# A change to a kernel

A Trainium2 kernel in raw Bass. Each change is traced through the code before it is run; then its result is given, and at the end why.

## The inputs

From the reference program:

~~~python
kernel_name = 'mk_vit_tower_postln_d1_tok_img256_r4_6442ec'
~~~

The reference program's inputs, by name, type and shape:

~~~text
x: float32 [32, 1, 224, 224]
L0_tok_W: float32 [64, 49]
L0_tok_b: float32 [64]
L0_tok_pos: float32 [1, 1024, 64]
L0_attn_Wq: float32 [64, 64]
L0_attn_bq: float32 [64]
L0_attn_Wk: float32 [64, 64]
L0_attn_bk: float32 [64]
L0_attn_Wv: float32 [64, 64]
L0_attn_bv: float32 [64]
L0_attn_Wo: float32 [64, 64]
L0_attn_bo: float32 [64]
L0_ffn_gate_w: float32 [64, 8]
L0_ffn_gate_b: float32 [8]
L0_ffn_w1: float32 [8, 64, 256]
L0_ffn_b1: float32 [8, 256]
L0_ffn_w2: float32 [8, 256, 64]
L0_ffn_b2: float32 [8, 64]
~~~

## The kernel

This version passes the check below. Parts that the changes do not touch are left out, as marked.

~~~python
from contextlib import ExitStack
import numpy as np
import concourse.bass as bass
from concourse import mybir
F32 = mybir.dt.float32
F32R = mybir.dt.float32r
BF16 = mybir.dt.bfloat16
U32 = mybir.dt.uint32
ALU = mybir.AluOpType
ACT = mybir.ActivationFunctionType
AX = mybir.AxisListType
NB = 32
S = 1024
D = 64
PATCH = 49
P = 128
NT = S // P
T = NB * S
E = 8
FF = 256
CAP = -(-5 * T // (4 * E))
SLOTS = E * CAP
EPS = 1e-5
FAR = float(1 << 20)
FMAX = 3.4028235e38
# ... lines 26 to 40 stand in the diff
        def sb(name, shape, dt=F32):
            return ctx.enter_context(nc.sbuf_tensor(name, shape, dt))
        def ps(name, shape):
            return ctx.enter_context(nc.psum_tensor(name, shape, F32))
        def sem(name):
            return ctx.enter_context(nc.semaphore(name))
        c_id = sb("c_id", [P, P])
        c_centre = sb("c_centre", [D, D])
        c_strict = sb("c_strict", [P, P])
        c_sum = sb("c_sum", [P, 1])
        c_desc = sb("c_desc", [P, E])
# ... lines 52 to 79 stand in the diff
        sK = [sb(f"sK{i}", [P, S], F32R) for i in range(2)]
        mR = [sb(f"mR{i}", [P, S], F32R) for i in range(2)]
        sR = [sb(f"sR{i}", [P, S], F32R) for i in range(2)]
# ... lines 83 to 97 stand in the diff
        vr = sb("vr", [P, NT])
        rstd = sb("rstd", [P, NT])
        rst2 = sb("rst2", [P, NT])
        lg = sb("lg", [P, NT, E])
# ... lines 102 to 117 left out
        rows = sb("rows", [P, 2, NT, ROW])
        o0 = sb("o0", [P, 2, NT, D])
# ... lines 120 to 140 left out
        p_misc = ps("p_misc", [P, 2, HALF])
        p_sm = ps("p_sm", [P, 2, HALF])
        p_st = ps("p_st", [P, 2, HALF])
        p_u = ps("p_u", [P, 2, HALF])
        def flat(t):
            return t[:, :, :].rearrange("p a b -> p (a b)")
        def tiles(t, w):
            return t[:, :, 0:4 * w].rearrange("p a (t c) -> p a t c", c=w)
        def four(ap):
            return ap.rearrange("p (a t) c -> p a t c", a=2)
        def per_token(ap, n):
            return ap.unsqueeze(2).broadcast_to([P, NT, n])
        def per_column(ap, n):
            return ap.unsqueeze(1).broadcast_to([P, NT, n])
        slots_c = slots.rearrange("(c p j) w -> c p j w", p=P, j=NT)
        slots_i = slots.rearrange("(k p a) w -> k p (a w)", p=P, a=20)
        out_rows = out.rearrange("b s d -> (b s) d")
# ... lines 158 to 164 stand in the diff
        init_stored = sem("init_stored")
        o0_stored = [sem(f"o0_stored{i}") for i in range(2)]
        scattered = [sem(f"scattered{i}") for i in range(2)]
        const_set = sem("const_set")
# ... lines 169 to 183 stand in the diff
        shift_ready = sem("shift_ready")
        st_done = sem("st_done")
        exp_done = sem("exp_done")
        pv_done = sem("pv_done")
# ... lines 188 to 190 left out
        t_ready = sem("t_ready")
        tail_g = sem("tail_g")
        uc_ready = sem("uc_ready")
        sq_ready = sem("sq_ready")
# ... lines 195 to 202 left out
        o0_ready = sem("o0_ready")
# ... lines 204 to 216 left out
        b_o_ready = sem("b_o_ready")
        b_scattered = [sem(f"b_scattered{i}") for i in range(2)]
        set_link = sem("set_link")
# ... lines 220 to 226 stand in the diff
            def has(b):
                return lambda k: 0 <= b + k < NB
            for b in range(-2, 3):
                step(b, b % 2, has(b))
            with eng.Fori(0, (NB - 8) // 2) as i:
                step(2 * i + 3, 1, has(3))
                step(2 * i + 4, 0, has(3))
            for b in range(NB - 5, NB + 2):
                step(b, b % 2, has(b))
        def after(eng, s, value):
            if not isinstance(value, int) or value > 0:
                eng.wait_ge(s, value)
        def wait_apart(eng, s, value):
            if not isinstance(value, int):
                value = eng.lower_val(value)
                eng.wait_ge(w_loaded, 16 * NW)
            if not isinstance(value, int) or value > 0:
                eng.wait_ge(s, value)
        def run_pairs(eng, step):
            step(0, True, False)
            with eng.Fori(1, E // 2 - 1) as i:
                step(i, False, False)
            step(E // 2 - 1, False, True)
        def chunk_in(i, m):
            return 16 * (2 * NCH // NIN) * i + 16 * (m // NIN) + 16
        block = ctx.enter_context(nc.Block())
        @block.sync
# ... lines 254 to 262 stand in the diff
                sp.dma_start(dst, src).then_inc(w_loaded, 16)
# ... lines 264 to 276 stand in the diff
                    if has(0):
                        sp.wait_ge(st_done, NT * b + NT)
                    for dst, src in ((mQ[par][0:D, :], hi[0:D, :]), (mQ[par][D:P, :], hi[0:D, :]),
# ... lines 280 to 285 stand in the diff
                sp.dma_start(b_w2[:, q, :, :], w2[e, :, :, :]).then_inc(e_loaded[q], 16)
                sp.dma_start(b_b2[:, q, :], b2[e, :, :]).then_inc(e_loaded[q], 16)
            def load_chunk(c, r):
                sp.dma_start(b_in[:, r, :, :], slots_c[c, :, :, :]).then_inc(c_loaded[r], 16)
            load_expert(0, 0)
            load_expert(1, 1)
            for p in range(2):
                sp.wait_ge(scattered[p], 16 * NT * NB // 2)
            for c in range(NIN):
                load_chunk(c, c)
            def pair(i, first, last):
                for m in range(2 * NCH):
                    if not (last and m + NIN >= 2 * NCH):
                        sp.wait_ge(b_o_ready, 2 * NCH * i + m + 1)
                        load_chunk(2 * NCH * i + m + NIN, m % NIN)
                    if not last and m % NCH == NCH - 1:
                        load_expert(2 * i + 2 + m // NCH, m // NCH)
            run_pairs(sp, pair)
            for p in range(2):
                sp.wait_ge(o0_stored[p], 16 * NB // 2)
                sp.wait_ge(b_scattered[p], 16 * NT * E * NCH // 2)
        @block.tensor
        def _(pe):
            pe.wait_ge(w_loaded, 16 * NW)
            pe.wait_ge(setup_v, 1)
            pe.matmul(p_misc[0:D, 0, 0:D], w_v[:, :], w_oTp[:, :], start=True, stop=True)
            pe.matmul(p_misc[0:D, 1, 0:E], c_centre[:, :], w_g[:, :], start=True, stop=True)
# ... lines 313 to 353 stand in the diff
                    after(pe, shift_ready, n)
                after(pe, max_done, NT * n + j)
                for a in range(2):
                    last = pe.matmul(p_sm[:, a, :], mQ[p][:, j * P:(j + 1) * P],
                                     sK[p][:, a * HALF:(a + 1) * HALF], start=True, stop=True)
                last.then_inc(sm_done, 1)
            def max_turn(n, p):
                wait_apart(pe, max_done, NT * n + NT)
                pe.transpose(p_sm[0:NT, 0, 0:P], mx[:, p, :], c_id[:, :]).then_inc(mt_done, 1)
            def scores(n, p, k):
                if k == 0:
                    pe.wait_ge(shift_ready, n + 1)
                after(pe, exp_done, NT * n + k)
                for a in range(2):
                    pe.matmul(p_st[:, a, :], sK[p][:, k * P:(k + 1) * P],
                              mQ[p][:, a * HALF:(a + 1) * HALF], start=True, stop=False)
                for a in range(2):
                    last = pe.matmul(p_st[:, a, :], sR[p][0:D + NT, k * P:(k + 1) * P],
                                     mR[p][0:D + NT, a * HALF:(a + 1) * HALF], start=False, stop=True)
# ... lines 373 to 379 stand in the diff
                    for k in (2 * r, 2 * r + 1):
                        c = D * (k % 2)
                        last = pe.matmul(p_u[c:c + D, a, :], vv[:, p, k, :],
# ... lines 383 to 394 stand in the diff
                                     uu[:, j * P:(j + 1) * P], w_j[:, :], start=True, stop=True)
                last.then_inc(turn_done, 1)
            def positions(n, v_next):
# ... lines 398 to 404 stand in the diff
                    pe.matmul(p_pos[:, j:NT, :], id16[:, :],
                              oh[:, j, :].unsqueeze(1).broadcast_to([P, NT - j, E]),
                              start=False, stop=False, skip_group_check=j > 0)
                pe.matmul(p_pos, strict16[:, :], per_column(ohs[:, :], E), start=False, stop=True)\
# ... lines 409 to 444 stand in the diff
                wait_apart(pe, c_loaded[r], chunk_in(i, m))
                wait_apart(pe, b_xT_ready, c)
                for j in range(NT):
                    last = pe.transpose(p_st[0:D, j // 4, (j % 4) * P:(j % 4 + 1) * P],
                                        b_in[:, r, j, 0:D], c_id[:, :])
                last.then_inc(b_t_done, 1)
            def hidden(c, q):
                pe.wait_ge(b_xT_ready, c + 1)
                for f in range(HB):
                    after(pe, b_relu, HB * c - HB + f + 1)
                    for a in range(2):
                        last = pe.matmul((p_sm, p_u)[f][:, a, :], b_w1[:, q, f * P:(f + 1) * P],
                                         b_xT[0:KA, a * HALF:(a + 1) * HALF], start=True, stop=True)
                    last.then_inc(b_h_done, 1)
            def pair(i, first, last):
                for m in range(2 * NCH):
# ... lines 461 to 464 left out
                    if not (last and m == 2 * NCH - 1):
                        rows_turn(i, m + 1)
                    pe.wait_ge(b_relu, HB * c + HB)
                    after(pe, b_y_read, c - 1)
# ... lines 469 to 472 left out
                    mm.then_inc(b_y_done, 1)
            rows_turn(0, 0)
# ... lines 475 to 498 stand in the diff
                act.activation(pT[k % 4][:, :], flat(p_st), ACT.Exp).then_inc(exp_done, 1)
            def u_copy(n):
                act.wait_ge(pv_done, 4 * n + 4)
                after(act, turn_done, n)
                act.activation(uu[:, :], flat(p_u), ACT.Copy).then_inc(u_ready, 1)
# ... lines 504 to 531 stand in the diff
                act.wait_ge(b_t_done, c + 1)
                after(act, b_h_done, HB * c)
                act.activation(b_xT[0:D, :], flat(p_st)[0:D, :], ACT.Copy).then_inc(b_xT_ready, 1)
            def variance(c):
                act.wait_ge(b_c_ready, c + 1)
                act.activation(b_sq[:, :, :], b_c[:, :, :], ACT.Square).then_inc(b_sq_ready, 1)
# ... lines 538 to 540 left out
            def pair(i, first, last):
                for m in range(2 * NCH):
                    c = 2 * NCH * i + m
                    after(act, b_y_done, c)
                    for f in range(HB):
                        act.wait_ge(b_h_done, HB * c + f + 1)
                        act.activation(b_h[:, f, :], flat((p_sm, p_u)[f]), ACT.Relu)\
                            .then_inc(b_relu, 1)
                    if not (last and m == 2 * NCH - 1):
# ... lines 550 to 553 left out
            xT_copy(0)
            run_pairs(act, pair)
# ... lines 556 to 576 stand in the diff
            dve.memset(b_big[:, 2, :], 0.0)
            dve.memset(acc[:, :], 0.0).then_inc(const_set, 1)
            dve.wait_ge(const_set, 1)
            dve.wait_ge(w_loaded, 16 * NW)
            dve.tensor_scalar(w_oTp[:, :], w_oT[:, :], w_oT[:, D - 1:D], None, ALU.subtract)\
                .then_inc(setup_v, 1)
# ... lines 583 to 615 stand in the diff
                    after(dve, mt_done, n - 1)
                dve.tensor_reduce(mx[:, p, j:j + 1], flat(p_sm), AX.X, ALU.max).then_inc(max_done, 1)
            def shift(n, p):
                dve.wait_ge(mt_done, n + 1)
                after(dve, st_done, NT * n - NT)
                dve.tensor_tensor(
                    mR[p][D:D + NT, :].rearrange("p (b c) -> p b c", c=P),
                    p_sm[0:NT, 0, 0:P].unsqueeze(1).broadcast_to([NT, NT, P]),
                    c_neg[:, :].unsqueeze(2).broadcast_to([NT, NT, P]), ALU.mult).then_inc(shift_ready, 1)
            TS = 3
            def attend(n, p):
                def step(i, ins):
# ... lines 628 to 642 stand in the diff
                dve.tensor_reduce(vs[:, :], sq[:, :, :], AX.X, ALU.add).then_inc(vs_ready, 1)
            def gate_step(n, i, ins):
                ins.then_inc(tail_g, 1)
# ... lines 646 to 652 stand in the diff
                gate_step(n, 3, dve.tensor_reduce(lm[:, :], lb[:, :, :], AX.X, ALU.max))
                after(dve, ex_ready, n)
                dve.tensor_tensor(ld[:, :, :], lb[:, :, :], per_token(lm[:, :], E), ALU.subtract)\
                    .then_inc(gap_ready, 1)
                dve.wait_ge(gap_ready, n + 1)
                gate_step(n, 4, dve.scalar_tensor_tensor(
                    out=pri[:, :, :], in0=ld[:, :, :], scalar=0.0, in1=per_column(c_desc[:, :], E),
                    op0=ALU.is_equal, op1=ALU.mult))
                gate_step(n, 5, dve.tensor_reduce(pm[:, :], pri[:, :, :], AX.X, ALU.max))
                gate_step(n, 6, dve.tensor_tensor(oh[:, :, :], pri[:, :, :], per_token(pm[:, :], E),
                                                  ALU.is_equal))
                with nc.allow_low_precision("counts up to 8"):
                    dve.tensor_reduce(ohs[:, :], oh[:, :, :].rearrange("p j e -> p e j"), AX.X, ALU.add)\
                        .then_inc(oh_ready, 1)
            def probability(n, p):
                dve.wait_ge(ex_ready, n + 1)
                gate_step(n, 7, dve.tensor_reduce(se[:, :], ex[:, :, :], AX.X, ALU.add))
                after(dve, scattered[p], of_parity(n - 2, p, 16 * NT) if not isinstance(n, int) or n >= 2
                      else 0)
                dve.reciprocal(rows[:, p, :, D], se[:, :]).then_inc(prob_ready, 1)
            def slot_index(n, p):
                dve.wait_ge(pos_done, n + 1)
                gate_step(n, 8, dve.tensor_scalar(far[:, :, :], p_pos, float(CAP), FAR,
                                                  ALU.is_gt, ALU.mult))
                dve.tensor_tensor(pa[:, :, :], p_pos, far[:, :, :], ALU.add).then_inc(pos_read, 1)
                dve.wait_ge(pos_read, n + 1)
                gate_step(n, 9, dve.tensor_tensor(pb[:, :, :], pa[:, :, :],
                                                  per_column(c_slot0[:, :], E), ALU.add))
                gate_step(n, 10, dve.tensor_tensor(pc[:, :, :], pb[:, :, :], oh[:, :, :], ALU.mult))
                gate_step(n, 11, dve.tensor_reduce(si[:, :], pc[:, :, :], AX.X, ALU.add))
                gate_step(n, 12, dve.tensor_copy(idx[:, p, :], si[:, :]))
                with nc.allow_low_precision("counts up to 256"):
                    gate_step(n, 13, dve.tensor_tensor(acc[:, :], acc[:, :], ohs[:, :], ALU.add))
            def step(b, par, has):
# ... lines 687 to 709 stand in the diff
                if has(1):
                    row_max(b + 1, q, 6)
                    row_max(b + 1, q, 7)
                if has(-1):
                    slot_index(b - 1, q)
            run_windows(dve, step)
            BS = 10
            def chunk(i, m):
# ... lines 718 to 720 left out
                def step(ins):
                    done[0] += 1
                    ins.then_inc(b_tail, 1)
                    wait_apart(dve, b_tail, BS * c + done[0])
# ... lines 725 to 727 left out
                dve.tensor_tensor(b_y[:, :, :], p_y[m % 2], per_column(b_b2[:, q, :], D), ALU.add)\
# ... lines 729 to 744 left out
                dve.tensor_reduce(b_vs[:, :], b_sq[:, :, :], AX.X, ALU.add).then_inc(b_vs_ready, 1)
# ... lines 746 to 749 left out
                step(dve.reciprocal(b_rs[:, :], b_sd[:, :]))
                dve.tensor_tensor(b_o[:, m % 2, :, :], b_c[:, :, :], per_token(b_rs[:, :], D), ALU.mult)\
                    .then_inc(b_o_ready, 1)
                assert done[0] == BS, done[0]
            def pair(i, first, last):
# ... lines 755 to 758 left out
        def _(pool):
# ... lines 760 to 764 left out
                pool.dma_start(slots_i[k, :, :], init[:, :, :].rearrange("p a w -> p (a w)"))\
                    .then_inc(init_stored, 16)
# ... lines 767 to 799 stand in the diff
                wait_apart(pool, o0_ready, n + 1)
                for j in range(NT):
                    pool.indirect_dma_start(slots, bass.IndirectOffsetOnAxis(ap=idx[:, p, j:j + 1], axis=0),
                                            rows[:, p, j, :], None, bounds_check=SLOTS - 1,
                                            oob_is_err=False).then_inc(scattered[p], 16)
            def step(b, par, has):
                if has(-2):
                    scatter(b - 2, par)
                if has(-1):
                    tail(b - 1, 1 - par)
            run_windows(pool, step)
            for p in range(2):
                pool.wait_ge(o0_stored[p], 16 * NB // 2)
            def pair(i, first, last):
                for m in range(2 * NCH):
                    wait_apart(pool, b_o_ready, 2 * NCH * i + m + 1)
                    for j in range(NT):
                        pool.indirect_dma_start(out_rows, bass.IndirectOffsetOnAxis(
# ... lines 818 to 824 stand in the diff
           L0_ffn_w2, L0_ffn_b2):
    import concourse.bacc as bacc
    from concourse.bass_utils import run_bass_kernel_spmd
    n = 32
    f = np.float32
    def columns(a):
        return a.reshape(*a.shape[:-1], P, NT).swapaxes(-1, -2).reshape(a.shape)
    patches = np.asarray(x).reshape(NB, n, 7, n, 7).transpose(0, 2, 4, 1, 3).reshape(NB, PATCH, S)
    wq, wk = np.asarray(L0_attn_Wq), np.asarray(L0_attn_Wk)
    up = np.concatenate([np.asarray(L0_ffn_w1), np.asarray(L0_ffn_b1)[:, None, :]], axis=1)
    down = np.asarray(L0_ffn_w2).reshape(E, HB, P, D).transpose(0, 2, 1, 3)
    sumcol = np.zeros((P, 1), f)
    sumcol[[D - 1, P - 1]] = 1
# ... lines 838 to 845 stand in the diff
        "wv": np.asarray(L0_attn_Wv),
# ... lines 847 to 853 stand in the diff
        "b2": np.broadcast_to(np.asarray(L0_ffn_b2)[:, None, :], (E, P, D)),
        "ident": np.eye(P, dtype=f),
        "centre": np.eye(D, dtype=f) - f(1 / D),
        "strict": np.triu(np.ones((P, P), f), 1),
        "sumcol": sumcol,
        "desc": np.broadcast_to(np.arange(E, 0, -1, dtype=f), (P, E)),
        "slot0": np.broadcast_to(np.arange(E, dtype=f) * CAP - 1, (P, E)),
        "tok0": np.arange(S, dtype=f).reshape(P, NT),
# ... lines 862 to 864 left out
    for name in _INS:
        a = np.ascontiguousarray(arrays[name])
        given[f"in_{name}"] = a
        args.append(nc.dram_tensor(f"in_{name}", a.shape, mybir.dt.from_np(a.dtype), kind="ExternalInput").ap())
    out = nc.dram_tensor("out_0", (NB, S, D), F32, kind="ExternalOutput").ap()
    build(nc, *args, out)
    r = run_bass_kernel_spmd(nc, [given], core_ids=[0])
    return r.results[0]["out_0"]
~~~

## The check

Each version is built for the chip and then run in the instruction-level simulator with its race detector on. The run must end, and the outputs must be finite and agree with the reference within bounds. A version can fail by a data race, a semaphore race, a deadlock, NaN or inf, wrong values, a read of memory that it has not written, or a refusal by the build. The simulator fills memory that was never written with NaN and refuses most reads of bytes that still belong to an earlier tile.

## Change 1, to the kernel above

~~~diff
--- before.py
+++ after.py
@@ -26,15 +26,16 @@
 ROW = D + 2
 KTOK = D + 1 + PATCH
 KA = D + 1
-NG = E + 1
-GV = D + NG + 2
-GT = D + NG + 1
+CG = D + E
+GH = CG + 2
+GP = D - 1 + GH
+GT = CG + 1
 HALF = 512
 CH = 1024
 NCH = CAP // CH
 NIN = 5
 HB = FF // P
-def build(nc, x, posT, tok_b, tok_wT, wqk, woT, wv, gw, bo_col, bv_col, bo_row, gb_row,
+def build(nc, x, posT, tok_bc, tok_w, wqk, woT, wv, gw, bo_col, bv_col, gb_row,
           w1, w2, b2, ident, centre, strict, sumcol, desc, slot0, tok0, out):
     slots = nc.dram_tensor("slots", (SLOTS, ROW), F32, kind="Internal").ap()
     with ExitStack() as ctx:
@@ -52,28 +53,27 @@
         c_slot0 = sb("c_slot0", [P, E])
         c_tok = sb("c_tok", [P, NT])
         c_gb = sb("c_gb", [P, E])
-        c_bo = sb("c_bo", [P, D])
         c_half = sb("c_half", [P, NT])
         c_neg = sb("c_neg", [E, E])
         id16 = sb("id16", [P, P], BF16)
         strict16 = sb("strict16", [P, P], BF16)
         ones16 = sb("ones16", [P, P], BF16)
-        w_tok = sb("w_tok", [P, D])
+        w_e = sb("w_e", [KA, KTOK])
         w_qk = sb("w_qk", [KA, 2 * D])
         w_oT = sb("w_oT", [D, D])
         w_oTp = sb("w_oTp", [D, D])
         w_v = sb("w_v", [D, D])
         w_g = sb("w_g", [D, E])
         w_bv = sb("w_bv", [D, 1])
-        w_gm = sb("w_gm", [D, NG])
+        w_cg = sb("w_cg", [D, CG])
         w_bl = sb("w_bl", [D, KA])
         w_lj = sb("w_lj", [D, P])
-        w_rj = sb("w_rj", [D, D + NG])
-        w_va = sb("w_va", [KA, GV])
+        w_all = sb("w_all", [KA, GP])
+        w_qkx = sb("w_qkx", [KTOK, 2 * D])
+        w_px = sb("w_px", [KTOK, GP])
         w_j = sb("w_j", [P, GT])
         init = sb("init", [P, 20, ROW])
         xt = sb("xt", [P, 2, S])
-        hT = sb("hT", [P, 2, S])
         hi = sb("hi", [P, S], F32R)
         lo = sb("lo", [P, S], F32R)
         mQ = [sb(f"mQ{i}", [P, S], F32R) for i in range(2)]
@@ -83,15 +83,14 @@
         mx = sb("mx", [P, 2, NT])
         pT = [sb(f"pT{i}", [P, S]) for i in range(4)]
         vv = sb("vv", [P, 2, NT, D])
-        hh = sb("hh", [P, 2, NT, GV])
+        hh = sb("hh", [P, 2, NT, GH])
         uu = sb("uu", [P, S])
         rs = sb("rs", [P, NT])
         kz = sb("kz", [P, NT])
         mk = sb("mk", [P, NT])
         rm = sb("rm", [P, NT])
-        tt = sb("tt", [P, NT, D + NG])
-        t2 = sb("t2", [P, NT, D + NG])
-        uc = sb("uc", [P, NT, D])
+        tt = sb("tt", [P, NT, CG])
+        uc = sb("uc", [P, NT, CG])
         sq = sb("sq", [P, NT, D])
         vs = sb("vs", [P, NT])
         ve = sb("ve", [P, 2, NT])
@@ -158,7 +157,6 @@
         p_y = [p_misc[:, i, :].rearrange("p (j d) -> p j d", d=D) for i in range(2)]
         turned = tiles(p_misc, GT)
         p_pos = p_misc[:, 1, 0:NT * E].rearrange("p (j e) -> p j e", e=E)
-        p_hh = p_misc[:, 0, :].rearrange("p (j d) -> p j d", d=D)
         w_loaded = sem("w_loaded")
         x_loaded = [sem(f"x_loaded{i}") for i in range(2)]
         spread = [sem(f"spread{i}") for i in range(2)]
@@ -169,15 +167,11 @@
         pool_set = sem("pool_set")
         setup_v = sem("setup_v")
         setup_p = sem("setup_p")
-        tok_done = sem("tok_done")
-        h_ready = sem("h_ready")
         qk_done = sem("qk_done")
         hi_ready = sem("hi_ready")
         lo_ready = sem("lo_ready")
         v_done = sem("v_done")
         v_ready = sem("v_ready")
-        hh_done = sem("hh_done")
-        hh_ready = sem("hh_ready")
         sm_done = sem("sm_done")
         max_done = sem("max_done")
         mt_done = sem("mt_done")
@@ -220,7 +214,7 @@
         pool_step = sem("pool_step")
         POOL_SET = 2
         GS = 13
-        NW = 21
+        NW = 20
         def of_parity(n, p, per):
             return (per // 2) * n + per - (per // 2) * p
         def run_windows(eng, step):
@@ -254,9 +248,9 @@
         def _(sp):
             for dst, src in ((c_id[:, :], ident), (c_centre[:, :], centre), (c_strict[:, :], strict),
                              (c_sum[:, :], sumcol), (c_desc[:, :], desc), (c_slot0[:, :], slot0),
-                             (c_tok[:, :], tok0), (c_gb[:, :], gb_row), (c_bo[:, :], bo_row),
-                             (w_tok[0:D, :], ident[0:D, 0:D]), (w_tok[D:D + 1, :], tok_b),
-                             (w_tok[KA:KTOK, :], tok_wT), (w_qk[:, :], wqk), (w_oT[:, :], woT),
+                             (c_tok[:, :], tok0), (c_gb[:, :], gb_row),
+                             (w_e[0:D, 0:D], ident[0:D, 0:D]), (w_e[0:D, D:KA], tok_bc),
+                             (w_e[0:D, KA:KTOK], tok_w), (w_qk[:, :], wqk), (w_oT[:, :], woT),
                              (w_v[:, :], wv), (w_g[:, :], gw), (w_bv[:, :], bv_col),
                              (w_bl[:, 0:D], ident[0:D, 0:D]), (w_bl[:, D:KA], bo_col),
                              (xt[0:D, 0, :], posT), (xt[0:D, 1, :], posT)):
@@ -264,13 +258,9 @@
             for p in range(2):
                 sp.dma_start(xt[KA:KTOK, p, :], x[p, :, :]).then_inc(x_loaded[p], 16)
             def step(b, par, has):
-                if has(4):
-                    sp.wait_ge(tok_done, b + 3)
-                    sp.dma_start(xt[KA:KTOK, par, :], x[b + 4, :, :]).then_inc(x_loaded[par], 16)
-                if has(-1):
-                    sp.wait_ge(o0_ready, b)
-                    sp.dma_start(out[b - 1, :, :].rearrange("(p j) d -> p j d", j=NT),
-                                 o0[:, 1 - par, :, :]).then_inc(o0_stored[1 - par], 16)
+                if has(3) and has(1):
+                    sp.wait_ge(v_done, 2 * b + 4)
+                    sp.dma_start(xt[KA:KTOK, 1 - par, :], x[b + 3, :, :]).then_inc(x_loaded[1 - par], 16)
                 if has(2):
                     sp.wait_ge(hi_ready, b + 3)
                     sp.wait_ge(lo_ready, b + 3)
@@ -280,6 +270,10 @@
                                      (sK[par][0:D, :], hi[D:P, :]), (sK[par][D:P, :], lo[D:P, :]),
                                      (mR[par][0:D, :], lo[0:D, :]), (sR[par][0:D, :], hi[D:P, :])):
                         sp.dma_start(dst.bitcast(F32), src.bitcast(F32)).then_inc(spread[par], 16)
+                if has(-1):
+                    sp.wait_ge(o0_ready, b)
+                    sp.dma_start(out[b - 1, :, :].rearrange("(p j) d -> p j d", j=NT),
+                                 o0[:, 1 - par, :, :]).then_inc(o0_stored[1 - par], 16)
             run_windows(sp, step)
             def load_expert(e, q):
                 sp.dma_start(b_w1[:, q, :], w1[e, :, :]).then_inc(e_loaded[q], 16)
@@ -313,41 +307,37 @@
             pe.matmul(p_sm[0:D, 0, 0:1], w_oTp[:, :], w_bv[:, :], start=True, stop=True)\
                 .then_inc(setup_p, 1)
             pe.wait_ge(setup_v, 2)
-            pe.matmul(p_st[0:KA, 0, 0:NG], w_bl[:, :], w_gm[:, :], start=True, stop=True)
-            pe.matmul(p_st[:, 1, 0:D + NG], w_lj[:, :], w_rj[:, :], start=True, stop=True)\
+            pe.matmul(p_st[0:KA, 0, 0:CG], w_bl[:, :], w_cg[:, :], start=True, stop=True)
+            pe.matmul(p_st[:, 1, 0:CG], w_lj[:, :], w_cg[:, :], start=True, stop=True)\
                 .then_inc(setup_p, 1)
+            pe.wait_ge(const_set, 1)
+            pe.matmul(p_u[0:KTOK, 0, 0:2 * D], w_e[:, :], w_qk[:, :], start=True, stop=True)
             pe.wait_ge(setup_v, 3)
-            pe.wait_ge(const_set, 1)
-            def token_product(n, p):
+            pe.matmul(p_u[0:KTOK, 1, 0:GP], w_e[:, :], w_all[:, :], start=True, stop=True)\
+                .then_inc(setup_p, 1)
+            pe.wait_ge(setup_v, 4)
+            def qk_product(n, p):
                 pe.wait_ge(x_loaded[p], of_parity(n, p, 16))
                 if isinstance(n, int) and n == 1:
                     pe.wait_ge(lo_ready, 1)
-                after(pe, hh_ready, n - 1)
+                after(pe, v_ready, 2 * n - 2)
                 after(pe, pos_read, n - 3)
                 for a in range(2):
-                    last = pe.matmul(p_misc[0:D, a, :], w_tok[0:KTOK, :],
+                    last = pe.matmul(p_misc[:, a, :], w_qkx[:, :],
                                      xt[0:KTOK, p, a * HALF:(a + 1) * HALF], start=True, stop=True)
-                last.then_inc(tok_done, 1)
-            def qk_product(n, p):
-                pe.wait_ge(h_ready, n + 1)
-                after(pe, t_ready, n - 2)
-                for a in range(2):
-                    last = pe.matmul(p_misc[:, a, :], w_qk[:, :],
-                                     hT[0:KA, p, a * HALF:(a + 1) * HALF], start=True, stop=True)
                 last.then_inc(qk_done, 1)
-            def v_product(n, p, qk_next):
-                if qk_next:
-                    pe.wait_ge(lo_ready, n + 2)
-                after(pe, t_ready, n - 1)
-                for j in range(NT):
-                    last = pe.matmul(p_misc[:, j // 4, (j % 4) * GV:(j % 4 + 1) * GV],
-                                     hT[0:KA, p, j * P:(j + 1) * P], w_va[:, :], start=True, stop=True)
+            def project(n, p, r, qk_next):
+                if r == 0:
+                    if qk_next:
+                        pe.wait_ge(lo_ready, n + 2)
+                    after(pe, t_ready, n - 1)
+                else:
+                    pe.wait_ge(v_ready, 2 * n + 1)
+                for j in range(4):
+                    t = 4 * r + j
+                    last = pe.matmul(p_misc[:, j // 2, (j % 2) * GP:(j % 2 + 1) * GP],
+                                     xt[0:KTOK, p, t * P:(t + 1) * P], w_px[:, :], start=True, stop=True)
                 last.then_inc(v_done, 1)
-            def h_turn(n, p):
-                wait_apart(pe, v_ready, n + 1)
-                for j in range(NT):
-                    last = pe.transpose(p_hh[:, j, :], hT[0:D, p, j * P:(j + 1) * P], c_id[0:D, 0:D])
-                last.then_inc(hh_done, 1)
             def max_scores(n, p, j):
                 if j == 0:
                     pe.wait_ge(spread[p], of_parity(n, p, 96))
@@ -373,7 +363,7 @@
                 last.then_inc(st_done, 1)
             def weighted_sum(n, p, r):
                 if r == 0:
-                    pe.wait_ge(v_ready, n + 1)
+                    pe.wait_ge(v_ready, 2 * n + 2)
                     after(pe, u_ready, n)
                 pe.wait_ge(exp_done, NT * n + 2 * r + 2)
                 for a in range(2):
@@ -383,12 +373,12 @@
                                          pT[k % 4][:, a * HALF:(a + 1) * HALF],
                                          start=(r == 0), stop=(r == 3))
                 last.then_inc(pv_done, 1)
-            def turn_sums(n, next_tok):
+            def turn_sums(n, qk_next):
                 pe.wait_ge(u_ready, n + 1)
-                if next_tok:
-                    pe.wait_ge(h_ready, n + 4)
+                if qk_next:
+                    pe.wait_ge(lo_ready, n + 4)
                 else:
-                    after(pe, hh_ready, min(n + 2, NB))
+                    after(pe, v_ready, 2 * min(n + 2, NB))
                     after(pe, pos_read, n)
                 for j in range(NT):
                     last = pe.matmul(p_misc[:, j // 4, (j % 4) * GT:(j % 4 + 1) * GT],
@@ -398,7 +388,7 @@
                 pe.wait_ge(oh_ready, n + 1)
                 after(pe, tail_g, GS * n)
                 if v_next:
-                    pe.wait_ge(v_ready, n + 3)
+                    pe.wait_ge(v_ready, 2 * n + 6)
                 pe.wait_ge(t_ready, n + 1)
                 pe.matmul(p_pos, ones16[:, :], per_column(acc[:, :], E), start=True, stop=False)
                 for j in range(NT):
@@ -409,36 +399,30 @@
                     .then_inc(pos_done, 1)
             def step(b, par, has):
                 q = 1 - par
-                if has(-1):
-                    weighted_sum(b - 1, q, 3)
                 if has(0):
                     max_turn(b, par)
                 if has(2):
-                    token_product(b + 2, par)
-                if has(0):
-                    scores(b, par, 0)
+                    qk_product(b + 2, par)
                 if has(-1):
-                    turn_sums(b - 1, has(2))
-                if has(0):
-                    scores(b, par, 1)
-                if has(2):
-                    qk_product(b + 2, par)
-                for k in range(2, NT):
-                    if has(1):
-                        max_scores(b + 1, q, k - 2 + (k > 5))
+                    weighted_sum(b - 1, q, 3)
+                for k in range(NT):
+                    if has(1) and k > 0:
+                        max_scores(b + 1, q, k - 1)
                     if has(0):
                         scores(b, par, k)
-                    if k % 2 == 0 and has(0):
+                    if k == 1 and has(-1):
+                        turn_sums(b - 1, has(2))
+                    if k in (2, 4) and has(0):
                         weighted_sum(b, par, k // 2 - 1)
-                    if k == 3 and has(1):
-                        v_product(b + 1, q, has(2))
-                    if k == 5 and has(1):
-                        h_turn(b + 1, q)
-                        max_scores(b + 1, q, 4)
-                if has(1):
-                    max_scores(b + 1, q, 7)
-                if has(-1):
-                    positions(b - 1, has(1))
+                    if k in (3, 5) and has(1):
+                        project(b + 1, q, k // 4, has(2))
+                    if k == 7:
+                        if has(1):
+                            max_scores(b + 1, q, 7)
+                        if has(-1):
+                            positions(b - 1, has(1))
+                        if has(0):
+                            weighted_sum(b, par, 2)
             run_windows(pe, step)
             def rows_turn(i, m):
                 c, r = 2 * NCH * i + m, m % NIN
@@ -475,24 +459,23 @@
             run_pairs(pe, pair)
         @block.scalar
         def _(act):
-            act.wait_ge(setup_v, 3)
-            def h_copy(n, p):
-                act.wait_ge(tok_done, n + 1)
-                after(act, hh_done, n - 1)
-                act.activation(hT[0:D, p, :], flat(p_misc)[0:D, :], ACT.Copy).then_inc(h_ready, 1)
+            act.wait_ge(setup_v, 4)
             def qk_high(n, p):
                 act.wait_ge(qk_done, n + 1)
                 if not isinstance(n, int) or n >= 1:
                     act.wait_ge(spread[1 - p], of_parity(n - 1, 1 - p, 96))
                 act.activation(hi[:, :], flat(p_misc), ACT.Copy).then_inc(hi_ready, 1)
-            def v_copy(n, p):
-                act.wait_ge(v_done, n + 1)
-                after(act, pv_done, 4 * n - 4)
-                after(act, uc_ready, n - 1)
-                pv = tiles(p_misc, GV)
-                act.activation(four(vv[:, p, :, 0:D - 1]), pv[:, :, :, 0:D - 1], ACT.Copy)
-                act.activation(four(hh[:, p, :, D:GV]), pv[:, :, :, D:GV], ACT.Copy)\
-                    .then_inc(v_ready, 1)
+            def v_copy(n, p, r):
+                act.wait_ge(v_done, 2 * n + r + 1)
+                if r == 0:
+                    after(act, pv_done, 4 * n - 4)
+                    after(act, uc_ready, n - 1)
+                pv = p_misc[:, :, 0:2 * GP].rearrange("p a (t c) -> p a t c", c=GP)
+                t = slice(4 * r, 4 * r + 4)
+                act.activation(vv[:, p, t, 0:D - 1].rearrange("p (a t) c -> p a t c", a=2),
+                               pv[:, :, :, 0:D - 1], ACT.Copy)
+                act.activation(hh[:, p, t, :].rearrange("p (a t) c -> p a t c", a=2),
+                               pv[:, :, :, D - 1:GP], ACT.Copy).then_inc(v_ready, 1)
             def exponent(n, k):
                 act.wait_ge(st_done, NT * n + k + 1)
                 after(act, pv_done, 4 * n + k // 2 - 1)
@@ -504,28 +487,25 @@
             def square(n):
                 act.wait_ge(uc_ready, n + 1)
                 after(act, vs_ready, n)
-                act.activation(sq[:, :, :], uc[:, :, :], ACT.Square).then_inc(sq_ready, 1)
+                act.activation(sq[:, :, :], uc[:, :, 0:D], ACT.Square).then_inc(sq_ready, 1)
             def gate_exp(n):
                 act.wait_ge(gap_ready, n + 1)
                 after(act, prob_ready, n)
                 act.activation(ex[:, :, :], ld[:, :, :], ACT.Exp).then_inc(ex_ready, 1)
             def step(b, par, has):
                 q = 1 - par
-                if has(-1):
-                    u_copy(b - 1)
                 if has(2):
-                    h_copy(b + 2, par)
+                    qk_high(b + 2, par)
                 for k in range(NT):
+                    if k == 0 and has(-1):
+                        u_copy(b - 1)
                     if has(0):
                         exponent(b, k)
-                    if k == 1 and has(2):
-                        qk_high(b + 2, par)
-                    if k == 3:
-                        if has(1):
-                            v_copy(b + 1, q)
-                        if has(-1):
-                            square(b - 1)
-                    if k == 5 and has(-1):
+                    if k in (3, 5) and has(1):
+                        v_copy(b + 1, q, k // 4)
+                    if k == 3 and has(-1):
+                        square(b - 1)
+                    if k == 4 and has(-1):
                         gate_exp(b - 1)
             run_windows(act, step)
             def xT_copy(c):
@@ -556,21 +536,22 @@
             variance(E * NCH - 1)
         @block.vector
         def _(dve):
-            links = [0]
+            links = [1]
             def link(ins):
                 links[0] += 1
                 ins.then_inc(set_link, 1)
                 dve.wait_ge(set_link, links[0])
             dve.memset(xt[D:KA, :, :], 1.0)
-            dve.memset(hT[D:KA, :, :], 1.0)
             dve.memset(b_xT[D:KA, :], 1.0)
             dve.memset(vv[:, :, :, D - 1:D], 1.0)
             for p in range(2):
                 dve.memset(sR[p][D:D + NT, :].bitcast(F32), 1.0)
             dve.memset(ones16[:, :], 1.0)
             dve.memset(c_half[:, :], -0.5)
-            dve.memset(w_va[:, :], 0.0)
-            dve.memset(w_gm[:, E:NG], 1.0 / D)
+            dve.memset(w_all[:, :], 0.0)
+            dve.memset(w_e[D:KA, :], 0.0).then_inc(set_link, 1)
+            dve.wait_ge(set_link, 1)
+            dve.memset(w_e[D:KA, D:KA], 1.0)
             dve.memset(b_eps[:, :], EPS)
             dve.memset(b_big[:, 0, :], 1e4)
             dve.memset(b_big[:, 1, :], -1e4)
@@ -583,33 +564,30 @@
             dve.tensor_copy(id16[:, :], c_id[:, :])
             dve.tensor_copy(strict16[:, :], c_strict[:, :])
             dve.tensor_scalar(c_neg[:, :], c_id[0:E, 0:E], -1.0, None, ALU.mult)
-            dve.tensor_copy(w_va[:, GV - 2:GV - 1], w_qk[:, 0:1])
-            dve.tensor_copy(w_va[:, GV - 1:GV], w_qk[:, D:D + 1])
+            dve.tensor_copy(w_all[:, GP - 2:GP - 1], w_qk[:, 0:1])
+            dve.tensor_copy(w_all[:, GP - 1:GP], w_qk[:, D:D + 1])
             dve.tensor_copy(w_j[:, GT - 1:GT], c_sum[:, :])
+            dve.tensor_copy(w_cg[:, 0:D], c_centre[:, :])
             dve.tensor_copy(w_lj[:, 0:D], c_id[0:D, 0:D])
-            dve.tensor_copy(w_lj[:, D:P], c_id[0:D, 0:D])
-            link(dve.tensor_copy(w_rj[:, 0:D], c_id[0:D, 0:D]))
-            dve.tensor_scalar(w_qk[:, 0:D], w_qk[:, 0:D], D ** -0.5, None, ALU.mult)
+            link(dve.tensor_copy(w_lj[:, D:P], c_id[0:D, 0:D]))
             dve.wait_ge(setup_p, 1)
-            dve.tensor_copy(w_va[0:D, 0:D], p_misc[0:D, 0, 0:D])
-            dve.tensor_copy(w_gm[:, 0:E], p_misc[0:D, 1, 0:E])
+            dve.tensor_copy(w_all[0:D, 0:D - 1], p_misc[0:D, 0, 0:D - 1])
+            dve.tensor_copy(w_cg[:, D:CG], p_misc[0:D, 1, 0:E])
             dve.tensor_copy(w_lj[:, D - 1:D], p_sm[0:D, 0, 0:1])
-            link(dve.tensor_copy(w_lj[:, P - 1:P], p_sm[0:D, 0, 0:1]))
-            dve.tensor_copy(w_rj[:, D:D + NG], w_gm[:, :]).then_inc(setup_v, 1)
+            dve.tensor_copy(w_lj[:, P - 1:P], p_sm[0:D, 0, 0:1]).then_inc(setup_v, 1)
             dve.wait_ge(setup_p, 2)
-            dve.tensor_copy(w_va[:, D:D + NG], p_st[0:KA, 0, 0:NG])
-            dve.tensor_copy(w_j[:, 0:D + NG], p_st[:, 1, 0:D + NG]).then_inc(setup_v, 1)
+            dve.tensor_copy(w_all[:, D - 1:D - 1 + CG], p_st[0:KA, 0, 0:CG])
+            dve.tensor_copy(w_j[:, 0:CG], p_st[:, 1, 0:CG]).then_inc(setup_v, 1)
+            dve.wait_ge(setup_p, 3)
+            dve.tensor_scalar(w_qkx[:, 0:D], p_u[0:KTOK, 0, 0:D], D ** -0.5, None, ALU.mult)
+            dve.tensor_copy(w_qkx[:, D:2 * D], p_u[0:KTOK, 0, D:2 * D])
+            dve.tensor_copy(w_px[:, :], p_u[0:KTOK, 1, 0:GP]).then_inc(setup_v, 1)
             def qk_low(n, p):
                 dve.wait_ge(hi_ready, n + 1)
                 if not isinstance(n, int) or n >= 1:
                     dve.wait_ge(spread[1 - p], of_parity(n - 1, 1 - p, 96))
                 dve.tensor_tensor(lo[:, :], flat(p_misc), hi[:, :].bitcast(F32), ALU.subtract)\
                     .then_inc(lo_ready, 1)
-            def residual(n, p):
-                dve.wait_ge(hh_done, n + 1)
-                after(dve, uc_ready, n - 1)
-                dve.tensor_tensor(hh[:, p, :, 0:D], p_hh, per_column(c_bo[:, :], D), ALU.add)\
-                    .then_inc(hh_ready, 1)
             def row_max(n, p, j):
                 dve.wait_ge(sm_done, NT * n + j + 1)
                 if j == 0:
@@ -628,15 +606,15 @@
                     ins.then_inc(tail_v, 1)
                     dve.wait_ge(tail_v, TS * n + i)
                 dve.wait_ge(turn_done, n + 1)
-                dve.wait_ge(v_ready, n + 1)
+                dve.wait_ge(v_ready, 2 * n + 2)
                 after(dve, uc_ready, n)
                 dve.reciprocal(rs[:, :].rearrange("p (a t) -> p a t", a=2), turned[:, :, :, GT - 1])
-                step(1, dve.tensor_scalar(kz[:, :], hh[:, p, :, GV - 1], 0.0, None, ALU.not_equal))
-                step(2, dve.scalar_tensor_tensor(out=mk[:, :], in0=hh[:, p, :, GV - 2], scalar=0.0,
+                step(1, dve.tensor_scalar(kz[:, :], hh[:, p, :, GH - 1], 0.0, None, ALU.not_equal))
+                step(2, dve.scalar_tensor_tensor(out=mk[:, :], in0=hh[:, p, :, GH - 2], scalar=0.0,
                                                  in1=kz[:, :], op0=ALU.not_equal, op1=ALU.mult))
                 step(3, dve.tensor_tensor(rm[:, :], rs[:, :], mk[:, :], ALU.mult))
-                dve.tensor_tensor(four(tt[:, :, :]), turned[:, :, :, 0:D + NG],
-                                  four(per_token(rm[:, :], D + NG)), ALU.mult).then_inc(t_ready, 1)
+                dve.tensor_tensor(four(tt[:, :, :]), turned[:, :, :, 0:CG],
+                                  four(per_token(rm[:, :], CG)), ALU.mult).then_inc(t_ready, 1)
             def sum_squares(n):
                 dve.wait_ge(sq_ready, n + 1)
                 after(dve, rstd_ready, n)
@@ -646,7 +624,7 @@
                 dve.wait_ge(tail_g, GS * n + i)
             def gate(n):
                 dve.wait_ge(rstd_ready, n + 1)
-                gate_step(n, 1, dve.tensor_tensor(lg[:, :, :], t2[:, :, D:D + E],
+                gate_step(n, 1, dve.tensor_tensor(lg[:, :, :], uc[:, :, D:CG],
                                                   per_token(rstd[:, :], E), ALU.mult))
                 gate_step(n, 2, dve.tensor_tensor(lb[:, :, :], lg[:, :, :],
                                                   per_column(c_gb[:, :], E), ALU.add))
@@ -687,23 +665,23 @@
                 q = 1 - par
                 if has(0):
                     shift(b, par)
+                if has(2):
+                    qk_low(b + 2, par)
+                if has(1):
+                    row_max(b + 1, q, 0)
                 if has(-1):
                     attend(b - 1, q)
                 if has(1):
-                    row_max(b + 1, q, 0)
-                if has(2):
-                    qk_low(b + 2, par)
-                if has(1):
-                    for j in (1, 2, 3):
-                        row_max(b + 1, q, j)
+                    row_max(b + 1, q, 1)
+                    row_max(b + 1, q, 2)
                 if has(-1):
                     sum_squares(b - 1)
                 if has(1):
-                    residual(b + 1, q)
-                    row_max(b + 1, q, 4)
+                    row_max(b + 1, q, 3)
                 if has(-1):
                     gate(b - 1)
                 if has(1):
+                    row_max(b + 1, q, 4)
                     row_max(b + 1, q, 5)
                 if has(-1):
                     probability(b - 1, q)
@@ -767,33 +745,32 @@
             pool.wait_ge(w_loaded, 16 * NW)
             pool.wait_ge(const_set, 1)
             pool.wait_ge(init_stored, 16 * (SLOTS // P // 20))
-            PS = 7
+            PS = 6
             def tail(n, p):
                 def step(i, ins):
                     ins.then_inc(pool_step, 1)
                     wait_apart(pool, pool_step, PS * n + i)
                 wait_apart(pool, t_ready, n + 1)
-                wait_apart(pool, hh_ready, n + 1)
+                wait_apart(pool, v_ready, 2 * n + 2)
                 wait_apart(pool, oh_ready, n)
-                step(1, pool.tensor_tensor(t2[:, :, :], tt[:, :, :], hh[:, p, :, 0:D + NG], ALU.add))
-                after(pool, sq_ready, n)
-                pool.tensor_tensor(uc[:, :, :], t2[:, :, 0:D], per_token(t2[:, :, D + E], D),
-                                   ALU.subtract).then_inc(uc_ready, 1)
+                wait_apart(pool, sq_ready, n)
+                pool.tensor_tensor(uc[:, :, :], tt[:, :, :], hh[:, p, :, 0:CG], ALU.add)\
+                    .then_inc(uc_ready, 1)
                 wait_apart(pool, vs_ready, n + 1)
-                step(2, pool.tensor_scalar(ve[:, 0, :], vs[:, :], 1.0 / D, EPS, ALU.mult, ALU.add))
+                step(1, pool.tensor_scalar(ve[:, 0, :], vs[:, :], 1.0 / D, EPS, ALU.mult, ALU.add))
                 pool.tensor_tensor(rstd[:, :], ve[:, 0, :], c_half[:, :], ALU.pow).then_inc(rstd_ready, 1)
-                step(3, pool.tensor_scalar(ve[:, 1, :], ve[:, 0, :], EPS, None, ALU.mult))
-                step(4, pool.tensor_scalar(vr[:, :], vs[:, :], 1.0 / D, None, ALU.mult))
-                step(5, pool.tensor_tensor(ve[:, 1, :], ve[:, 1, :], vr[:, :], ALU.add))
-                step(6, pool.tensor_tensor(rst2[:, :], ve[:, 1, :], c_half[:, :], ALU.pow))
+                step(2, pool.tensor_scalar(ve[:, 1, :], ve[:, 0, :], EPS, None, ALU.mult))
+                step(3, pool.tensor_scalar(vr[:, :], vs[:, :], 1.0 / D, None, ALU.mult))
+                step(4, pool.tensor_tensor(ve[:, 1, :], ve[:, 1, :], vr[:, :], ALU.add))
+                step(5, pool.tensor_tensor(rst2[:, :], ve[:, 1, :], c_half[:, :], ALU.pow))
                 if not isinstance(n, int) or n >= 2:
                     pool.wait_ge(scattered[p], of_parity(n - 2, p, 16 * NT))
                     pool.wait_ge(o0_stored[p], of_parity(n - 2, p, 16))
-                pool.tensor_tensor(rows[:, p, :, 0:D], uc[:, :, :], per_token(rstd[:, :], D), ALU.mult)
+                pool.tensor_tensor(rows[:, p, :, 0:D], uc[:, :, 0:D], per_token(rstd[:, :], D), ALU.mult)
                 pool.tensor_copy(rows[:, p, :, D + 1], c_tok[:, :])
-                pool.tensor_tensor(o0[:, p, :, :], uc[:, :, :], per_token(rst2[:, :], D), ALU.mult)\
+                pool.tensor_tensor(o0[:, p, :, :], uc[:, :, 0:D], per_token(rst2[:, :], D), ALU.mult)\
                     .then_inc(o0_ready, 1)
-                step(7, pool.tensor_scalar(c_tok[:, :], c_tok[:, :], float(S), None, ALU.add))
+                step(6, pool.tensor_scalar(c_tok[:, :], c_tok[:, :], float(S), None, ALU.add))
             def scatter(n, p):
                 wait_apart(pool, prob_ready, n + 1)
                 wait_apart(pool, tail_g, GS * n + GS)
@@ -818,7 +795,7 @@
                             ap=b_ix[:, m % 2, j:j + 1], axis=0), b_o[:, m % 2, j, :], None,
                             bounds_check=T - 1, oob_is_err=False).then_inc(b_scattered[m % 2], 16)
             run_pairs(pool, pair)
-_INS = ["x", "posT", "tok_b", "tok_wT", "wqk", "woT", "wv", "gw", "bo_col", "bv_col", "bo_row", "gb_row",
+_INS = ["x", "posT", "tok_bc", "tok_w", "wqk", "woT", "wv", "gw", "bo_col", "bv_col", "gb_row",
         "w1", "w2", "b2", "ident", "centre", "strict", "sumcol", "desc", "slot0", "tok0"]
 def kernel(x, L0_tok_W, L0_tok_b, L0_tok_pos, L0_attn_Wq, L0_attn_bq, L0_attn_Wk, L0_attn_bk, L0_attn_Wv,
            L0_attn_bv, L0_attn_Wo, L0_attn_bo, L0_ffn_gate_w, L0_ffn_gate_b, L0_ffn_w1, L0_ffn_b1,
@@ -838,8 +815,8 @@
     arrays = {
         "x": columns(patches),
         "posT": columns(np.asarray(L0_tok_pos)[0].T),
-        "tok_b": np.asarray(L0_tok_b)[None, :],
-        "tok_wT": np.asarray(L0_tok_W).T,
+        "tok_bc": np.asarray(L0_tok_b)[:, None],
+        "tok_w": np.asarray(L0_tok_W),
         "wqk": np.concatenate([np.concatenate([wq.T, wk.T], axis=1),
                                np.concatenate([np.asarray(L0_attn_bq), np.asarray(L0_attn_bk)])[None]]),
         "woT": np.asarray(L0_attn_Wo).T,
@@ -847,7 +824,6 @@
         "gw": np.asarray(L0_ffn_gate_w),
         "bo_col": np.asarray(L0_attn_bo)[:, None],
         "bv_col": np.asarray(L0_attn_bv)[:, None],
-        "bo_row": np.broadcast_to(np.asarray(L0_attn_bo), (P, D)),
         "gb_row": np.broadcast_to(np.asarray(L0_ffn_gate_b), (P, E)),
         "w1": up,
         "w2": down,
~~~

### Trace

**Step 1. Hunks in order.**
- Constants: CG=72, GH=74, GP=63+74=137, GT=73 replace NG, GV and the old GT.
- Buffers: `w_tok, w_gm, w_rj, w_va, hT, t2, c_bo` go. `w_e, w_cg, w_all, w_qkx, w_px` come. `hh` is 74 wide; `tt` and `uc` are 72 wide.
- `p_hh` and the `tok_done, h_ready, hh_done, hh_ready` semaphores go; NW becomes 20.
- SP: x is prefetched three ahead on `v_done`; the o0 store moves after the spread.
- PE: token and qk products merge; `project` has two halves; `h_turn` goes; the step order changes.
- ACT: `h_copy` goes; `v_copy` has two halves.
- DVE: setup is rewritten, `residual` goes, the order changes.
- Pool: `uc = tt + hh` directly; PS=6.
- Host: transposed token arrays, no `bo_row`.

**Step 2. Load count and `w_e`.** The list holds 6 + 2 + 3 (`w_e`) + 2 + 3 + 2 (`w_bl`) + 2 (`xt`) = 20 DMAs, so NW agrees. The `w_e` DMAs fill rows 0–63: columns 0:64, 64:65 and 65:114. Row 64 gets a memset of 0, then `dve.wait_ge(set_link, 1)`, then 1.0 at column 64. `links = [1]` makes the later link wait for 2, which is the second increment. PE waits `w_loaded` and `const_set`. DVE is FIFO, so the later `acc` memset's increment covers row 64. Every byte is written before the first read.

**Step 3. Setup algebra.** `w_e.T @ w_qk` is 114×128 with K=65, and column 64 of `w_e` is (tok_b, 1), matching the ones row of `xt`. The scale by D^-0.5 moves to `w_qkx[:, 0:D]`; the mask columns stay unscaled and are tested only against zero. The columns of `w_all` are 0:63 from v·oTp, 63:135 from p_st, and 135 and 136 for the mask: exactly 137. `w_cg` is [centre | centre·g], so `hh` and `w_j` already yield centred residuals and gate terms. The old mean subtraction becomes redundant. The 63 kept v columns differ from the full ones by a shift common to all outputs, which centring removes. Values agree up to rounding.

**Step 4. Setup ordering.** `setup_v` counts w_oTp, the last w_lj copy, w_j, then w_px: 4. `setup_p` counts 3. The p_sm overwrite of `w_lj` column 63 follows the link on the copies. p_st is read before `setup_v` 3, and p_u banks 0 and 1 are read after `setup_p` 3. PE enters the loop after `setup_v` 4, so no PSUM bank has a live reader then.

**Step 5. Can p_misc be overwritten early?** PE order in step b is qk(b+2), turn(b-1), project(b+1,0), project(b+1,1), positions(b-1).
- qk waits `v_ready` 2n-2 = 2b+2, the second half of project b, and `pos_read` b-1, the read of positions(b-2). For n=1 it waits `lo_ready` 1.
- turn waits `lo_ready` n+4 = b+3. At the end, b=30 uses `v_ready` 62, while b=31 and 32 use 64, plus `pos_read` n.
- project r=0 waits `lo_ready` b+3 and `t_ready` b; r=1 waits `v_ready` 2n+1.
- positions waits `v_ready` 2n+6 = 2b+4 and `t_ready` b.

Each writer waits for its predecessor's reader. Two 137-wide tiles take 274 of 512 columns. `j // 2` as bank matches the `(a t)` split with a=2 in `v_copy`.

**Step 6. The x prefetch.** At b=-1, x[2] goes to slot 0 after `v_done` 2, when project(0) has finished; at b=28, x[31] is loaded. The slot is (b+3)%2 = 1-par, last read by project(b+1), which is count 2b+4. `x_loaded[0]` for n=2 must reach 8·2+16 = 32: two loads. x[0] and x[1] come before the loop, and `has(1)` excludes b=-2. No reader is overtaken, and no two loads in flight share a count.

**Step 7. Does the new order deadlock at the start?** Step -2: qk(0), qk_high, qk_low, spread 0. Step -1: qk(1); qk_low(1) needs spread 0, issued in SP step -2. project(0,0) needs `lo_ready` 2, and project(0,1) needs `v_ready` 1 from ACT. SP then sees `v_done` 2, loads x[2] and issues spread 1. Step 0: max_turn(0) needs `max_done` 8, which DVE reached in step -1. All of it proceeds.

**Step 8. A middle trip, step b.**
- DVE runs shift, qk_low, row_max 0, then attend. attend needs turn_sums, which PE reaches at k=1 after max_scores 0, needing only `lo_ready` and u_copy.
- PE at k=3 needs row_max 1, after attend. v_copy(b+1,0) needs `uc_ready` b: Pool tail(b-1) needs `t_ready` b, `v_ready` 2b, `oh_ready` b-1 and `sq_ready` b-1, all satisfied earlier.
- square then frees sum_squares, and row_max 3 frees max_scores 4 at k=5. scores(b,5) needs exponent(b,4), which ACT issues before gate_exp, so project(b+1,1) runs.
- gate needs `rstd_ready` from Pool after `vs_ready`, and gate_exp needs its `gap_ready`. gate's earlier row maxes need only max_scores up to 3.
- exponent(b,6) needs `pv_done` 4b+2, from weighted sum 1 at k=4; scores(b,7) follows. Weighted sum 2 now runs at k=7; its first dependent is exponent(b+1,0), needing 4b+3.

No cycle appears. The SP store wait on `o0_ready` b follows the x load and spread of step b, which PE step b+1 needs.

**Step 9. Tail hazards.** Does Pool rewrite `uc` under a reader? gate(n-1) reads `uc[:, :, D:CG]` and is closed by `oh_ready` n. square(n-1) is closed by `sq_ready` n. Pool's own reads end before `step(6)`'s wait. `tt` is rewritten after `uc_ready` n. `hh[p]` and `vv[p]` are rewritten after `uc_ready` n-1 and `pv_done` 4n-4, which cover item n-2. The next `vs` write follows `sq_ready` n+1, hence tail(n)'s `uc`, hence the `vr` read before it. PS=6 matches steps 1 to 6.

**Step 10. Attention buffers.** p_u: weighted_sum(b,0) waits `u_ready` b. pT[2] and pT[3] are rewritten by exponents 2 and 3 of b after `pv_done` 4b. p_sm: max_scores j=0 waits `shift_ready`. These all hold.

**Step 11. Legality and space.** Pool touches only SBUF. DVE's PSUM operations take one PSUM input. The removed `hT` frees 8 KiB per partition, more than the new weights take. No removed name remains in the printed lines; the unseen lines cannot be checked.

**Step 12. Forecast.** No fault was found. The riskiest new access is Pool's `uc` write while gate may still read its gate columns, closed by `wait_apart(pool, oh_ready, n)`. The remaining risk is rounding that flips an expert choice. The forecast is a pass.

Verdict before the run: it passes the check (chance of passing: 87 in 100).

### Result

The version passed the check.

## Why change 1 passed

A near version failed with a data race:

~~~text
PsumBankConflict: PSUM bank conflict (core 0): Activation READ(p_misc) and the earlier PE WRITE(p_misc) both use PSUM bank 0, partitions 0-31, and nothing orders them: the earlier instruction is PE instruction #10 and engine Activation is only synchronized with PE instructions through #9.
Prior Instruction I-454 :  PE Matmult wait:S[x_loaded1]>=16 out=[dt.float32@p_misc_set:[[1024, 128], [1, 512]]] in=[dt.float32@xt_set+1024:[[2048, 114], [1, 512]], dt.float32@w_qkx_set:[[128, 114], [1, 128]]] start_tensor_calc=True stop_tensor_calc=True tile_size=(128, 128) tile_position=(0, 0) 
[cut]
~~~

From that version to this one:

~~~diff
--- before.py
+++ after.py
@@ -319,4 +319,6 @@
             def qk_product(n, p):
                 pe.wait_ge(x_loaded[p], of_parity(n, p, 16))
+                if isinstance(n, int) and n == 1:
+                    pe.wait_ge(lo_ready, 1)
                 after(pe, v_ready, 2 * n - 2)
                 after(pe, pos_read, n - 3)
~~~

The merged `qk_product` writes both banks of `p_misc`, which ACT's `qk_high` and DVE's `qk_low` read.

For n of 2 or more, `after(pe, v_ready, 2 * n - 2)` orders it: that count includes `project(n - 2)`, whose first half waited for `lo_ready` n, and `qk_low` reads after `hi_ready`. For n = 1 the count is 0, `after` emits nothing, and no projection lies between products 0 and 1. Only `if isinstance(n, int) and n == 1: pe.wait_ge(lo_ready, 1)` holds the second product back.

The near version lacks that line. Its message names a PE matmul with `wait:S[x_loaded1]>=16` reading `xt_set+1024`, so product 1. Seven setup matmuls and two of product 0 come before it, which makes it #10. Activation synchronized only through #9, the end of product 0, so the reader is likely `qk_high(0)`; the message cuts off before naming it.

The deciding rule comes from the message and the Trainium skill's PSUM page: two engines on one bank and quadrant must be ordered. In the old kernel the same guard stood in `token_product`.

On a chip. No chip run of this version is shown, and a pass in the simulator leaves that open.

The trace in hindsight. The forecast was right. Step 5 decided it: it listed the readers' counts for every `p_misc` writer of step b, including "For n=1 it waits `lo_ready` 1", although it did not say that the `v_ready` count is 0 there, and step 12 named `uc` as riskier.

One clause of step 8 is false: the first wait that needs weighted sum 2 is not `exponent(b+1,0)`'s. ACT issues `u_copy(b)` before it in step b+1, and `u_copy(b)` waits for `pv_done` 4b+4. The conclusion stands, because PE reaches `weighted_sum(b,3)` early in step b+1, after `max_turn` and `qk_product`, and neither waits for `u_copy(b)`. The other counts hold. Recounted: 20 loads, 137 columns in `w_all`, 274 columns per bank, `v_ready` 62 then 64 at the end, 32 for `x_loaded[0]` at n = 2.

The pass settles, for the simulator, the start-up order of step 7 and the rounding doubt of step 12. Step 11 left names in unprinted lines open; the build settles those.

To carry over. When stages that share a PSUM tensor are merged or reordered, work out each wait's value for the first items: where a count such as `2 * n - 2` becomes 0, find the separate wait that orders the writer after the earlier readers.
